# Start-up credits for the semaphores of the general (fallback) attention path

A Trainium2 kernel in raw Bass, reviewed for correctness before it was run.

## The reference

~~~python
import numpy as np
import jax
import jax.numpy as jnp
def _softmax(x, axis=-1):
    return jax.nn.softmax(x, axis=axis)
def _gelu(x):
    return jax.nn.gelu(x, approximate=True)
def _silu(x):
    return jax.nn.silu(x)
def _sigmoid(x):
    return jax.nn.sigmoid(x)
def _layernorm(x, axis=-1, eps=1e-05):
    m = jnp.mean(x, axis=axis, keepdims=True)
    v = jnp.var(x, axis=axis, keepdims=True)
    return (x - m) / jnp.sqrt(v + eps)
def _scatter_add(tgt, idx, src, axis=0):
    return tgt.at[idx].add(src)
def _segment_sum(src, seg, n):
    return jax.ops.segment_sum(src, seg, n)
kernel_name = 'mk_gnn_ffn_d1_gnn_r8_b69f6c'
def setup_inputs(seed: int=0):
    np.random.seed(seed)
    _w = jnp.asarray
    def _rec_inputs():
        import jax
        import jax.numpy as jnp
        _gk = jax.random.key(seed)
        x = 3.789e-05 + 1 * jax.random.normal(jax.random.fold_in(_gk, 1), (6250, 256), jnp.float32)
        _s = jax.random.randint(jax.random.fold_in(_gk, 2), (50000,), 0, 6250, jnp.int32)
        _d = jax.random.randint(jax.random.fold_in(_gk, 3), (50000,), 0, 6250, jnp.int32)
        _loop = jnp.arange(6250, dtype=jnp.int32)
        src = jnp.concatenate([_s, _d, _loop])
        dst = jnp.concatenate([_d, _s, _loop])
        _o = jnp.argsort(dst, stable=True)
        src = src[_o]
        dst = dst[_o]
        edge_attr3_1x1 = jax.random.uniform(jax.random.fold_in(_gk, 12), (106250, 1, 1), jnp.float32, 0.0, 0.999998)
        return (x, src, dst, edge_attr3_1x1)
    x, src, dst, edge_attr3_1x1 = _rec_inputs()
    def _L0_gnn_setup():
        import jax, jax.numpy as jnp
        import numpy as np
        N, F_IN, H, OUT, E = (4000, 256, 4, 64, 64000)
        NEG_SLOPE = 0.2
        key = jax.random.key(seed)
        ks = jax.random.split(key, 7)
        return {'feat': jax.random.normal(ks[0], (N, F_IN), dtype=jnp.float32), 'dist': jax.random.uniform(ks[1], (E, 1, 1), dtype=jnp.float32), 'W': jax.random.normal(ks[2], (F_IN, H * OUT), dtype=jnp.float32) * (1.0 / np.sqrt(F_IN)), 'w_att_src': jax.random.normal(ks[3], (1, H, OUT), dtype=jnp.float32) * 0.1, 'w_att_dst': jax.random.normal(ks[4], (1, H, OUT), dtype=jnp.float32) * 0.1, 'src': jax.random.randint(ks[5], (E,), 0, N, dtype=jnp.int32), 'dst': jax.random.randint(ks[6], (E,), 0, N, dtype=jnp.int32)}
    _L0_gnn_all = _L0_gnn_setup()
    _L0_gnn_in = {k: v for k, v in _L0_gnn_all.items() if k in ('W', 'w_att_src', 'w_att_dst')}
    del _L0_gnn_all
    def _L0_ffn_setup():
        import jax, jax.numpy as jnp
        import numpy as np
        BN_EPS = 0.001
        def _bn(h, g, b, m, v):
            return g * (h - m) * jax.lax.rsqrt(v + BN_EPS) + b
        key = jax.random.key(seed)
        ks = jax.random.split(key, 8)
        B, F, Df = (256, 64, 256)
        E, H, D = (8, 256, 256)
        s1 = 1.0 / np.sqrt(Df)
        s2 = 1.0 / np.sqrt(H)
        return {'x': jax.random.normal(ks[0], (B, F, Df), jnp.float32), 'Wr': jax.random.normal(ks[1], (Df, E), jnp.float32) * s1, 'br': jnp.zeros((E,), jnp.float32), 'W1': jax.random.normal(ks[2], (E, Df, H), jnp.float32) * s1, 'b1': jnp.zeros((E, H), jnp.float32), 'g1': jnp.ones((E, H), jnp.float32), 'be1': jnp.zeros((E, H), jnp.float32), 'm1': jnp.zeros((E, H), jnp.float32), 'v1': jnp.ones((E, H), jnp.float32), 'W2': jax.random.normal(ks[3], (E, H, H), jnp.float32) * s2, 'b2': jnp.zeros((E, H), jnp.float32), 'g2': jnp.ones((E, H), jnp.float32), 'be2': jnp.zeros((E, H), jnp.float32), 'm2': jnp.zeros((E, H), jnp.float32), 'v2': jnp.ones((E, H), jnp.float32), 'Wo': jax.random.normal(ks[4], (E, H, D), jnp.float32) * s2, 'bo': jnp.zeros((E, D), jnp.float32)}
    _L0_ffn_all = _L0_ffn_setup()
    _L0_ffn_in = {k: v for k, v in _L0_ffn_all.items() if k in ('Wr', 'br', 'W1', 'b1', 'g1', 'be1', 'm1', 'v1', 'W2', 'b2', 'g2', 'be2', 'm2', 'v2', 'Wo', 'bo')}
    del _L0_ffn_all
    return {'x': x, 'src': src, 'dst': dst, 'edge_attr3_1x1': edge_attr3_1x1, 'L0_gnn_W': _L0_gnn_in['W'], 'L0_gnn_w_att_src': _L0_gnn_in['w_att_src'], 'L0_gnn_w_att_dst': _L0_gnn_in['w_att_dst'], 'L0_ffn_Wr': _L0_ffn_in['Wr'], 'L0_ffn_br': _L0_ffn_in['br'], 'L0_ffn_W1': _L0_ffn_in['W1'], 'L0_ffn_b1': _L0_ffn_in['b1'], 'L0_ffn_g1': _L0_ffn_in['g1'], 'L0_ffn_be1': _L0_ffn_in['be1'], 'L0_ffn_m1': _L0_ffn_in['m1'], 'L0_ffn_v1': _L0_ffn_in['v1'], 'L0_ffn_W2': _L0_ffn_in['W2'], 'L0_ffn_b2': _L0_ffn_in['b2'], 'L0_ffn_g2': _L0_ffn_in['g2'], 'L0_ffn_be2': _L0_ffn_in['be2'], 'L0_ffn_m2': _L0_ffn_in['m2'], 'L0_ffn_v2': _L0_ffn_in['v2'], 'L0_ffn_Wo': _L0_ffn_in['Wo'], 'L0_ffn_bo': _L0_ffn_in['bo']}
def reference(x, src, dst, edge_attr3_1x1, L0_gnn_W, L0_gnn_w_att_src, L0_gnn_w_att_dst, L0_ffn_Wr, L0_ffn_br, L0_ffn_W1, L0_ffn_b1, L0_ffn_g1, L0_ffn_be1, L0_ffn_m1, L0_ffn_v1, L0_ffn_W2, L0_ffn_b2, L0_ffn_g2, L0_ffn_be2, L0_ffn_m2, L0_ffn_v2, L0_ffn_Wo, L0_ffn_bo):
    import jax
    import jax.numpy as jnp
    def _L0_gnn_ref(feat, dist, W, w_att_src, w_att_dst, src, dst):
        import jax, jax.numpy as jnp
        import numpy as np
        N, F_IN, H, OUT, E = (4000, 256, 4, 64, 64000)
        NEG_SLOPE = 0.2
        n = feat.shape[0]
        ft = (feat @ W).reshape(n, H, OUT)
        e_src = jnp.sum(ft * w_att_src, axis=-1, keepdims=True)
        e_dst = jnp.sum(ft * w_att_dst, axis=-1, keepdims=True)
        e = e_src[src] + e_dst[dst]
        e = jnp.where(e >= 0, e, NEG_SLOPE * e)
        emax = jax.ops.segment_max(e, dst, num_segments=n)
        ex = jnp.exp(e - emax[dst])
        denom = jax.ops.segment_sum(ex, dst, num_segments=n)
        a = ex / denom[dst] * dist
        m = ft[src] * a
        out = jax.ops.segment_sum(m, dst, num_segments=n)
        return out.reshape(n, H * OUT)
    def _L0_ffn_ref(x, Wr, br, W1, b1, g1, be1, m1, v1, W2, b2, g2, be2, m2, v2, Wo, bo):
        import jax, jax.numpy as jnp
        import numpy as np
        BN_EPS = 0.001
        def _bn(h, g, b, m, v):
            return g * (h - m) * jax.lax.rsqrt(v + BN_EPS) + b
        feat = jnp.mean(x, axis=0)
        w = jax.nn.softmax(feat @ Wr + br, axis=-1)
        h = jnp.einsum('bfd,edh->bfeh', x, W1) + b1
        h = jax.nn.relu(_bn(h, g1, be1, m1, v1))
        h = jnp.einsum('bfeh,ehk->bfek', h, W2) + b2
        h = jax.nn.relu(_bn(h, g2, be2, m2, v2))
        y = jnp.einsum('bfeh,ehd->bfed', h, Wo) + bo
        return jnp.einsum('bfed,fe->bfd', y, w)
    x = x + _L0_gnn_ref(_layernorm(x, axis=-1), edge_attr3_1x1, L0_gnn_W, L0_gnn_w_att_src, L0_gnn_w_att_dst, src, dst)
    x = x + _L0_ffn_ref(_layernorm(x, axis=-1)[None], L0_ffn_Wr, L0_ffn_br, L0_ffn_W1, L0_ffn_b1, L0_ffn_g1, L0_ffn_be1, L0_ffn_m1, L0_ffn_v1, L0_ffn_W2, L0_ffn_b2, L0_ffn_g2, L0_ffn_be2, L0_ffn_m2, L0_ffn_v2, L0_ffn_Wo, L0_ffn_bo)[0]
    return x
_drawn_inputs = setup_inputs
def setup_inputs(seed=0):
    import zlib
    import numpy as np
    out = dict(_drawn_inputs(seed))
    spreads = {'L0_ffn_br': (0.0, 0.1),
     'L0_ffn_b1': (0.0, 0.325),
     'L0_ffn_g1': (1.0, 0.2),
     'L0_ffn_be1': (0.0, 0.331),
     'L0_ffn_m1': (0.0, 0.322),
     'L0_ffn_v1': (1.0, 0.6),
     'L0_ffn_b2': (0.0, 0.1),
     'L0_ffn_g2': (1.0, 0.2),
     'L0_ffn_be2': (0.0, 0.1),
     'L0_ffn_m2': (0.0, 0.1),
     'L0_ffn_v2': (1.0, 0.569),
     'L0_ffn_bo': (0.0, 0.1)}
    factors = {}
    for name, (base, spread) in spreads.items():
        noise = np.random.default_rng([zlib.crc32(name.encode()), seed]).standard_normal(out[name].shape)
        drawn = base * np.exp(spread * noise) if base else spread * noise
        out[name] = jnp.asarray(drawn.astype(out[name].dtype))
    for name, factor in factors.items():
        out[name] = (out[name] * factor).astype(out[name].dtype)
    return out
~~~

## The kernel before

This version passed the check below.

Parts that the change does not touch are left out, as marked.

~~~python
from contextlib import ExitStack
import concourse.bass as bass
from concourse import mybir
ALU = mybir.AluOpType
ACT = mybir.ActivationFunctionType
AX = mybir.AxisListType
F32 = mybir.dt.float32
I32 = mybir.dt.int32
U32 = mybir.dt.uint32
P = 128
NT = 125
D = 256
KC = D // P
H = 4
DH = D // H
ROW = D + H
ROWX = ROW + H
TE = 18
WIN = P * TE
TH = TE * H
EX = 8
SLOPE = 0.2
LN_EPS = 1e-5
BN_EPS = 1e-3
BIG = 1e37
TINY = 1e-30
RING = 2
ROUTE = 2 * TE * 2 * H
YS = EX + 1
GNN_STEPS = 23
FFN_STEPS = 3
# ... lines 32 to 60 left out
class Chain:
# ... lines 62 to 68 left out
    def settle(self, alone=None):
        self.eng.wait_ge(self.sem, self.base + self.count)
        if alone is not None:
            self.eng.sem_inc(alone, 1)
def gnn_ffn_kernel(nc, x, src, dst, dist, W, att_src, att_dst, Wr, br, W1, b1, g1, be1, m1, v1, W2, b2, g2, be2,
                   m2, v2, Wo, bo, out):
    N = x.shape[0]
    E = src.shape[0]
    TILES = N // NT
    NP = TILES // 2
    EB = E // NT
    assert NP * 2 * NT == N and EB * NT == E and TILES + 1 <= P and NP >= 4
    EPAD = (-(E + WIN)) % P
    PADDED = E + WIN + EPAD
    with ExitStack() as ctx:
        def sb(name, shape, dt=F32):
            return ctx.enter_context(nc.sbuf_tensor(name, shape, dt))
        def bank(name):
            return ctx.enter_context(nc.psum_tensor(name, [P, 512], F32))
        def sem(name):
            return ctx.enter_context(nc.semaphore(name))
        table = nc.dram_tensor("table", [N, ROW], F32, kind="Internal").ap()
        src_pad = nc.dram_tensor("src_pad", [PADDED], I32, kind="Internal").ap()
        dst_pad = nc.dram_tensor("dst_pad", [PADDED + P], I32, kind="Internal").ap()
        dist_pad = nc.dram_tensor("dist_pad", [PADDED], F32, kind="Internal").ap()
        ident = sb("ident", [P, P])
        iota_i = sb("iota_i", [P, NT], I32)
        iota = sb("iota", [P, NT])
        base_i = sb("base_i", [P, TILES], I32)
        base = sb("base", [P, TILES])
        node_i = sb("node_i", [P, TILES], I32)
        node = sb("node", [P, TILES])
        ids_i = sb("ids_i", [P, TILES], I32)
        bound_i = sb("bound_i", [P, 1], I32)
        bound = sb("bound", [P, 1])
# ... lines 104 to 117 left out
        wx = sb("wx", [P, KC, ROWX])
        edst = sb("edst", [P, TILES, H])
        plan_i = sb("plan_i", [1, P + 1], I32)
        gath = sb("gath", [P, RING, 2, TE, ROW])
# ... lines 122 to 179 left out
        setup_done = sem("setup_done")
        passed = sem("passed")
        win_in = [sem("win_in0"), sem("win_in1")]
        dstT_in = sem("dstT_in")
        rows_in = [sem("rows_in0"), sem("rows_in1")]
        esrc_kept = sem("esrc_kept")
        rel_ready, turn_done, turn_kept, seg_done, back_done, back_kept = (
            sem("rel_ready"), sem("turn_done"), sem("turn_kept"), sem("seg_done"), sem("back_done"), sem("back_kept"))
        onehot_ready, onehotT_ready, nodes_done, edm_ready, edge_done = (
            sem("onehot_ready"), sem("onehotT_ready"), sem("nodes_done"), sem("edm_ready"), sem("edge_done"))
        logit_ready, ex_ready, msg_ready, agg_done = (
            sem("logit_ready"), sem("ex_ready"), sem("msg_ready"), sem("agg_done"))
        var_ready, std_ready, xn_ready, xT_done, xT_ready = (
            sem("var_ready"), sem("std_ready"), sem("xn_ready"), sem("xT_done"), sem("xT_ready"))
        route_done, rsub_ready, rexp_ready, gate_ready, gateT_done, gateT_kept = (
            sem("route_done"), sem("rsub_ready"), sem("rexp_ready"), sem("gate_ready"), sem("gateT_done"),
            sem("gateT_kept"))
        h1_done, h1_kept, h2_done, h2_kept, y_done, y_added = (
            sem("h1_done"), sem("h1_kept"), sem("h2_done"), sem("h2_kept"), sem("y_done"), sem("y_added"))
        out_stored = [sem("out_stored0"), sem("out_stored1")]
        table2 = nc.dram_tensor("table2", [N, ROW], F32, kind="Internal").ap()
        CH = -(-E // P)
        gp_rows = gath[:, 0, 0, 0, :]
        gp_acc = gath[:, 0, 0, 1, :]
        gp_res = gath[:, 0, 0, 2, :]
        gp_dst_row = gath[:, 0, 1, 0, 0:P].bitcast(I32)
        gp_away = gath[:, 0, 1, 1, 0:P]
        gp_val = gath[:, 0, 1, 2:4, :].rearrange("p a c -> p (a c)")[:, 0:H * P].rearrange("p (h e) -> p h e", h=H)
        gp_onehot = gath[:, 0, 1, 4, 0:NT]
        gp_onehot_t = gath[:, 0, 1, 5, 0:P]
        gp_nmax, gp_cmax, gp_zmax = (gath[:, 0, 1, 6, i * H:(i + 1) * H] for i in range(3))
        gp_edm = gath[:, 0, 1, 7, 0:2 * H]
        gp_z, gp_l, gp_w, gp_den = (gath[:, 0, 1, 8, i * H:(i + 1) * H] for i in range(4))
        gp_src = sb("gp_src", [P, 1], U32)
        gp_dst = sb("gp_dst", [P, 1], I32)
        gp_dist = sb("gp_dist", [P, 1])
        gp_rel = sb("gp_rel", [P, 1])
        table_ready = sem("table_ready")
        gp_dve = sem("gp_dve")
        max_in, max_rows, sum_in, sum_rows = sem("max_in"), sem("max_rows"), sem("sum_in"), sem("sum_rows")
        max_spread, max_free, tile_go = sem("max_spread"), sem("max_free"), sem("tile_go")
        sum_masks, sum_edge, sum_logit, sum_ex, sum_msg, sum_agg, sum_free = (
            sem("sum_masks"), sem("sum_edge"), sem("sum_logit"), sem("sum_ex"),
            sem("sum_msg"), sem("sum_agg"), sem("sum_free"))
        res_ready, res_stored, gp_tables, gp_plan = sem("res_ready"), sem("res_stored"), sem("gp_tables"), sem("gp_plan")
        MAX_STEPS, SUM_STEPS, TILE_STEPS = 3, 5, 5
        def general(eng, path):
            eng.wait_ge(p_ready, 1)
            flag = eng.value_load(plan_i[0:1, P:P + 1], min_val=0, max_val=2 * P)
            with eng.If(flag > 0):
                path()
        xin = x_res
        xnt = x1
        ft_rows = gath[:, 0, 0, 0:4, :].rearrange("p (r u) c -> p r u c", r=2)
        dst_all = gath[:, 1, 0, :, :].rearrange("p t c -> p (t c)")[:, 0:EB].bitcast(I32)
        dst_prev = gath[:, 1, 1, :, :].rearrange("p t c -> p (t c)")[:, 0:EB].bitcast(I32)
        blk = onehot[:, 0, :, :].rearrange("p t c -> p (t c)")[:, 0:EB].bitcast(I32)
        scr = onehot[:, 1, :, :].rearrange("p t c -> p (t c)")[:, 0:EB]
        scr2 = onehot_t[:, 0, 0:EB]
        att = onehot_t[:, 1, 0:2 * D].rearrange("p (k c) -> p k c", k=2)
        att_prod = onehot_t[:, 1, 2 * D:2 * D + D]
        J = TILES + 1
        blk_i = sb("blk_i", [P, 1], I32)
        plan_cols = sb("plan_cols", [P, 5])
        coarse, fine, startf, blkf, bad1 = (plan_cols[:, i:i + 1] for i in range(5))
        plan_f = sb("plan_f", [1, 3 * P + 1])
        first_dst = sb("first_dst", [P, J])
        x_pairs = x.rearrange("(g u p) d -> g p u d", u=2, p=NT)
        out_pairs = out.rearrange("(g u p) d -> g p u d", u=2, p=NT)
        table_pairs = table.rearrange("(g u p) d -> g p u d", u=2, p=NT)
        block = ctx.enter_context(nc.Block())
        PER_WIN = 16 * 7
        PER_ROWS = 16 * 2 * TE
        @block.sync
        def _(sp):
            sp.dma_start(wx[:, :, 0:D], W.rearrange("(c k) n -> k c n", k=P)).then_inc(attn_in, 16)
            sp.dma_start(att[:, 0, :], att_src.rearrange("a h c -> a (h c)").broadcast_to([P, D])).then_inc(attn_in, 16)
            sp.dma_start(att[:, 1, :], att_dst.rearrange("a h c -> a (h c)").broadcast_to([P, D])).then_inc(attn_in, 16)
            def load_x(g):
                if not g.begins(2):
                    sp.wait_ge(t_norm, g.n * 2 - 2)
                sp.dma_start(xin[0:NT, g.par, :, :], x_pairs[g.n]).then_inc(t_x[g.par], 16)
            load_x(Pair(0, 0))
            load_x(Pair(0, 1))
            sp.wait_ge(fills, 1)
            sp.dma_start(dst_pad[1:1 + E].rearrange("(a b) -> a b", a=NT), dst.rearrange("(a b) -> a b", a=NT)).then_inc(pads_src, 16)
            sp.dma_start(src_pad[0:E].rearrange("(a b) -> a b", a=NT), src.rearrange("(a b) -> a b", a=NT)).then_inc(pads_src, 16)
            sp.dma_start(dist_pad[0:E].rearrange("(a b) -> a b", a=NT),
                         dist.rearrange("(a b) c d -> a (b c d)", a=NT)).then_inc(pads_src, 16)
            sp.dma_start(src_pad[E:E + WIN].rearrange("(a b) -> a b", a=P), pad_fill[:, 0:TE]).then_inc(pads_src, 16)
            sp.dma_start(dist_pad[E:E + WIN].rearrange("(a b) -> a b", a=P).bitcast(I32), pad_fill[:, 0:TE]).then_inc(pads_src, 16)
            sp.dma_start(dst_all[0:NT, :], dst.rearrange("(a b) -> a b", a=NT)).then_inc(p_in, 16)
            sp.wait_ge(fills, 2)
            sp.dma_start(dst_pad[1 + E:1 + E + WIN].rearrange("(a b) -> a b", a=P), neg_fill[:, 0:TE]).then_inc(pads_src, 16)
            sp.dma_start(dst_pad[0:1].rearrange("(a b) -> a b", a=1), neg_fill[0:1, 0:1]).then_inc(pads_src, 16)
            sp.wait_ge(pads_src, 16 * 7)
            sp.dma_start(dst_prev[0:NT, :], dst_pad[0:E].rearrange("(a b) -> a b", a=NT)).then_inc(p_in, 16)
            over_pairs(sp, 2, NP, load_x)
            sp.wait_ge(t_stored[0], 16 * ((NP + 1) // 2))
            sp.wait_ge(t_stored[1], 16 * (NP // 2))
            sp.nop().then_inc(table_ready, 1)
            def path():
                with sp.Fori(0, TILES) as j:
                    sp.wait_ge(res_ready, j + 1)
                    sp.dma_start(table2[bass.ds(j * NT, NT), :], gp_res[0:NT, :]).then_inc(res_stored, 16)
                    sp.wait_ge(res_stored, j * 16 + 16)
                    sp.sem_inc(passed, 1)
                sp.wait_ge(sum_free, TILES * CH)
                sp.dma_start(table.rearrange("(a b) c -> a (b c)", a=NT), table2.rearrange("(a b) c -> a (b c)", a=NT)).then_inc(gp_tables, 16)
                sp.dma_start(src_pad[0:N].rearrange("(p j) -> p j", p=NT), ids_i[0:NT, :]).then_inc(gp_tables, 16)
                sp.dma_start(dst_pad[1:1 + N].rearrange("(p j) -> p j", p=NT), ids_i[0:NT, :]).then_inc(gp_tables, 16)
                sp.dma_start(dst_pad[1 + N:1 + N + WIN].rearrange("(a b) -> a b", a=P), neg_fill[:, 0:TE]).then_inc(gp_tables, 16)
                sp.dma_start(dist_pad[0:N].rearrange("(p j) -> p j", p=NT), ones[0:NT, 0:TILES]).then_inc(gp_tables, 16)
                sp.wait_ge(gp_tables, 16 * 5)
                sp.wait_ge(gp_plan, 1)
            general(sp, path)
            sp.nop().then_inc(setup_done, 1)
            def load_windows(g):
                for u in range(2):
                    first = sp.value_load(plan_i[0:1, bass.ds(g.n * 2 + u, 1)], min_val=0, max_val=E)
                    for buf, dram, off in ((src_win, src_pad.bitcast(U32), 0), (dst_win, dst_pad, 1), (dist_win, dist_pad, 0)):
                        sp.dma_start(buf[:, g.par, u, :], dram[bass.ds(first + off, WIN)].rearrange("(p t) -> p t", t=TE)).then_inc(win_in[g.par], 16)
                sp.dma_start(x_res[0:NT, g.par, :, :], x_pairs[g.n]).then_inc(win_in[g.par], 16)
            def load_dstT(g):
                for u in range(2):
                    first = sp.value_load(plan_i[0:1, bass.ds(g.n * 2 + u, 1)], min_val=0, max_val=E)
                    sp.dma_start(onehot_t[:, u, :].bitcast(I32),
                                 dst_pad[bass.ds(first + 1, WIN)].rearrange("(a t) -> a t", a=1).broadcast_to([P, WIN])).then_inc(dstT_in, 16)
            def store(f):
                sp.wait_ge(y_added, f.n * YS + YS)
                sp.sem_inc(passed, 1)
                sp.dma_start(out_pairs[f.n], x1[0:NT, f.par, :, :]).then_inc(out_stored[f.par], 16)
            load_windows(Pair(0, 0))
            load_dstT(Pair(0, 0))
            load_windows(Pair(0, 1))
            sp.wait_ge(edge_done, 1)
            load_dstT(Pair(0, 1))
            def turn(f):
                sp.wait_ge(agg_done, f.n * 2 + 2)
                sp.wait_ge(xn_ready, f.n * 2 + 2)
                sp.sem_inc(passed, 1)
                load_windows(f + 2)
                sp.wait_ge(edge_done, f.n + 2)
                sp.sem_inc(passed, 1)
                load_dstT(f + 2)
                store(f)
            over_pairs(sp, 0, NP - 2, turn)
            store(Pair(0, NP - 2))
            store(Pair(0, NP - 1))
            sp.wait_ge(out_stored[0], 16 * ((NP + 1) // 2))
            sp.wait_ge(out_stored[1], 16 * (NP // 2))
        @block.gpsimd
        def _(pool):
            pool.memset(ident[:], 1.0).then_inc(consts, 1)
            pool.memset(pad_fill[:], 0).then_inc(fills, 1)
            pool.memset(neg_fill[:], -1).then_inc(fills, 1)
            pool.memset(ones[:], 1.0).then_inc(consts, 1)
            pool.memset(eps_ln[:], LN_EPS).then_inc(consts, 1)
            pool.wait_ge(consts, 3)
            pool.affine_select(out=ident[:], in_=ident[:], compare_op=ALU.is_equal, fill=0.0, base=0,
                               pattern=[[1, P]], channel_multiplier=-1).then_inc(consts, 1)
            pool.iota(iota_i[:], [[1, NT]], base=0, channel_multiplier=0).then_inc(consts, 1)
            pool.iota(base_i[:], [[NT, TILES]], base=0, channel_multiplier=0).then_inc(consts, 1)
            pool.iota(node_i[:], [[NT, TILES]], base=0, channel_multiplier=1).then_inc(consts, 1)
            pool.iota(ids_i[:], [[1, TILES]], base=0, channel_multiplier=TILES).then_inc(consts, 1)
            pool.iota(bound_i[:], [[1, 1]], base=0, channel_multiplier=NT).then_inc(consts, 1)
            pool.wait_ge(p_block, 1)
            pool.indirect_dma_start(blk[0:J, :], None, dst.rearrange("(a b) -> a b", a=NT),
                                    bass.IndirectOffsetOnAxis(blk_i[0:J, 0:1].bitcast(U32), 0)).then_inc(p_fetched, 16)
            def path():
                pool.wait_ge(table_ready, 1)
                with pool.Fori(0, TILES) as j:
                    with pool.Fori(0, CH) as i:
                        pool.wait_ge(max_free, j * CH + i)
                        pool.dma_start(gp_src[:], src_pad[bass.ds(i * P, P)].rearrange("(p a) -> p a", a=1).bitcast(U32)).then_inc(max_in, 16)
                        pool.dma_start(gp_dst_row, dst_pad[bass.ds(i * P + 1, P)].rearrange("(a e) -> a e", a=1).broadcast_to([P, P])).then_inc(max_in, 16)
                        pool.wait_ge(max_in, i * 32 + 32)
                        pool.sem_inc(passed, 1)
                        pool.indirect_dma_start(gp_rows, None, table, bass.IndirectOffsetOnAxis(gp_src[:, 0:1], 0)).then_inc(max_rows, 16)
                    pool.wait_ge(max_free, j * CH + CH)
                    pool.sem_inc(passed, 1)
                    with pool.Fori(0, CH) as i:
                        pool.wait_ge(sum_free, j * CH + i)
                        pool.dma_start(gp_src[:], src_pad[bass.ds(i * P, P)].rearrange("(p a) -> p a", a=1).bitcast(U32)).then_inc(sum_in, 16)
                        pool.dma_start(gp_dst[:], dst_pad[bass.ds(i * P + 1, P)].rearrange("(p a) -> p a", a=1)).then_inc(sum_in, 16)
                        pool.dma_start(gp_dist[:], dist_pad[bass.ds(i * P, P)].rearrange("(p a) -> p a", a=1)).then_inc(sum_in, 16)
                        pool.dma_start(gp_dst_row, dst_pad[bass.ds(i * P + 1, P)].rearrange("(a e) -> a e", a=1).broadcast_to([P, P])).then_inc(sum_in, 16)
                        pool.wait_ge(sum_in, i * 64 + 64)
                        pool.sem_inc(passed, 1)
                        pool.indirect_dma_start(gp_rows, None, table, bass.IndirectOffsetOnAxis(gp_src[:, 0:1], 0)).then_inc(sum_rows, 16)
                    pool.wait_ge(sum_free, j * CH + CH)
                    pool.sem_inc(passed, 1)
                    pool.inc_swdge_sem([max_in, max_rows, sum_in, sum_rows], [32 * CH, 16 * CH, 64 * CH, 16 * CH], mode="sub")
                    pool.nop().then_inc(tile_go, 1)
            general(pool, path)
            pool.wait_ge(setup_done, 1)
            def gather(g):
                pool.wait_ge(win_in[g.par], (g.half + 1) * PER_WIN)
                if not g.begins(2):
                    pool.wait_ge(agg_done, g.n * 2 - 2)
                pool.sem_inc(passed, 1)
                for u in range(2):
                    for t in range(TE):
                        pool.indirect_dma_start(gath[:, g.par, u, t, :], None, table,
                                                bass.IndirectOffsetOnAxis(src_win[:, g.par, u, t:t + 1], 0)
                                                ).then_inc(rows_in[g.par], 16)
            over_pairs(pool, 0, NP, gather, peel=2)
        @block.tensor
        def _(pe):
            pe.wait_ge(consts, 9)
            pe.wait_ge(small_in, 16 * 13)
            for l in range(2):
                mm = pe.transpose(bankC[:, l * 80:l * 80 + 80], bn_rows[0:80, l, :], ident[0:80, 0:80])
            mm.then_inc(bn_turned, 1)
            def turn_x(g):
                pe.wait_ge(t_norm, g.n * 2 + 2)
                if not g.begins(1):
                    pe.wait_ge(t_xT, g.n)
                for u in range(2):
                    for c in range(KC):
                        mm = pe.transpose(bankA[:, (u * KC + c) * NT:(u * KC + c + 1) * NT],
                                          xnt[0:NT, g.par, u, c * P:(c + 1) * P], ident[0:NT, 0:NT])
                mm.then_inc(t_turned, 1)
            def project(g):
                pe.wait_ge(t_xT, g.n + 1)
                if not g.begins(1):
# ... lines 406 to 501 left out
                    pe.wait_ge(h1_kept, f.n * EX + e)
                layer(w1, e, lambda c: xT[:, f.par, c, :, :].rearrange("p u n -> p (u n)"), bankH1).then_inc(h1_done, 1)
            def layer2(f, e):
                pe.wait_ge(h1_kept, f.n * EX + e + 1)
                if e or not f.begins(1):
                    pe.wait_ge(h2_kept, f.n * EX + e)
                layer(w2, e, lambda c: h1[:, c, :, :].rearrange("p u n -> p (u n)"), bankH2).then_inc(h2_done, 1)
            def layer3(f, e):
                pe.wait_ge(h2_kept, f.n * EX + e + 1)
                pe.wait_ge(y_added, f.n * YS + e + 1)
                for u in range(2):
                    for c in range(KC):
                        mm = pe.matmul(bankY[0:NT, u * D:(u + 1) * D], h2[:, c, u, :], wo[:, e * KC + c, :],
                                       start=(c == 0), stop=(c == KC - 1))
                mm.then_inc(y_done, 1)
            def body(f, g):
                attention = {0: lambda: turn_logits(g), 1: lambda: turn_back(g), 2: lambda: to_nodes(g),
                             3: lambda: to_edges(g), 5: lambda: aggregate(g, 0), 6: lambda: aggregate(g, 1),
                             8: lambda: turn_x1(g), 9: lambda: route(g)}
                for s in range(EX + 2):
                    if f is not None:
                        if s < EX:
                            layer1(f, s)
                        if s == 0:
                            turn_gate(f)
                        if s == 1:
                            out_bias(f)
                        if 1 <= s <= EX:
                            layer2(f, s - 1)
                        if s >= 2:
                            layer3(f, s - 2)
                    if g is not None and s in attention:
                        attention[s]()
            def path():
                with pe.Fori(0, TILES) as j:
                    pe.wait_ge(tile_go, j)
                    pe.sem_inc(passed, 1)
                    with pe.Fori(0, CH) as i:
                        pe.wait_ge(max_rows, i * 16 + 16)
                        for h in range(H):
                            mm = pe.matmul(bankA[0:NT, h * P:(h + 1) * P], gp_rows[:, D + h:D + h + 1].broadcast_to([P, NT]),
                                           ident[:, :], start=True, stop=True)
                        mm.then_inc(max_spread, 1)
                    with pe.Fori(0, CH) as i:
                        pe.wait_ge(sum_masks, j * CH + i + 1)
                        pe.matmul(bankB[:, 0:2 * H], gp_onehot_t[0:NT, :], gp_edm[0:NT, :], start=True, stop=True).then_inc(sum_edge, 1)
                        pe.wait_ge(sum_msg, j * CH + i + 1)
                        pe.matmul(bankE[0][0:NT, 0:ROW], gp_onehot[:, :], gp_rows[:, :], start=True, stop=True).then_inc(sum_agg, 1)
            general(pe, path)
            pe.wait_ge(weights_in, 16 * 3)
            body(None, Pair(0, 0))
            over_pairs(pe, 0, NP - 1, lambda f: body(f, f + 1), peel=1)
            body(Pair(0, NP - 1), None)
        @block.scalar
        def _(act):
            act.dma_start(wr[:], Wr.rearrange("(c k) e -> k c e", k=P)).then_inc(small_in, 16)
            act.dma_start(br_row[:], br.rearrange("(a e) -> a e", a=1)).then_inc(small_in, 16)
            act.dma_start(bo_rows[:], bo).then_inc(small_in, 16)
            for l, params in enumerate(((b1, g1, be1, m1, v1), (b2, g2, be2, m2, v2))):
                for i, prm in enumerate(params):
                    act.dma_start(bn_rows[16 * i:16 * i + 16, l, :], prm.rearrange("e (c k) -> (e c) k", k=P)).then_inc(small_in, 16)
            for buf, dram in ((w1, W1), (w2, W2), (wo, Wo)):
                act.dma_start(buf[:], dram.rearrange("e (c k) n -> k (e c) n", k=P)).then_inc(weights_in, 16)
            act.wait_ge(consts, 3)
            def root(g):
                act.wait_ge(t_var, g.n + 1)
                act.activation(std[0:NT, :], mv[0:NT, :, 1], ACT.Sqrt, bias=eps_ln[0:NT, :]).then_inc(t_std, 1)
            def keep_xT(g):
                act.wait_ge(t_turned, g.n + 1)
                if not g.begins(2):
                    act.wait_ge(t_ft, g.n * 2 - 2)
# ... lines 573 to 658 left out
            def path():
                with act.Fori(0, TILES) as j:
                    with act.Fori(0, CH) as i:
                        act.wait_ge(sum_logit, j * CH + i + 1)
                        act.activation(gp_rows[:, D:ROW], gp_l, ACT.Exp).then_inc(sum_ex, 1)
            general(act, path)
            act.wait_ge(bn_ready, 1)
# ... lines 666 to 669 left out
        def _(dve):
# ... lines 671 to 692 left out
            def norm(g):
# ... lines 694 to 697 left out
                own.did(ins)
                own.settle(alone=passed)
                for u in range(2):
                    ins = dve.bn_aggr(mv[0:NT, u, :], stats[0:NT, u, :])
# ... lines 702 to 732 left out
            dve.nop().then_inc(p_row, 1)
            dve.wait_ge(bn_turned, 1)
            own.did(dve.tensor_copy(bn_cols[:].rearrange("p l k c -> p (l k c)"), bankC[:, 0:2 * 5 * EX * KC]))
            own.settle()
            dve.tensor_scalar(bn_cols[:, :, 4, :], bn_cols[:, :, 4, :], BN_EPS, None, ALU.add).then_inc(bn_sum, 1)
            dve.wait_ge(p_flag, 1)
            own.did(dve.tensor_copy(plan_f[:, 0:J], bankH2[0:1, 0:J]))
            own.did(dve.tensor_copy(plan_f[:, P:P + 1], bankH2[0:1, P:P + 1]))
            own.settle()
            own.did(dve.tensor_tensor(plan_f[:, 2 * P:2 * P + TILES], plan_f[:, 1:J], plan_f[:, 0:TILES], ALU.subtract))
            own.settle()
            own.did(dve.tensor_scalar(plan_f[:, 2 * P:2 * P + TILES], plan_f[:, 2 * P:2 * P + TILES], float(WIN), None,
                                      ALU.is_gt))
            own.settle()
            own.did(dve.tensor_reduce(plan_f[:, 3 * P:3 * P + 1], plan_f[:, 2 * P:2 * P + TILES], AX.X, ALU.add))
            own.settle()
            own.did(dve.tensor_tensor(plan_f[:, P:P + 1], plan_f[:, P:P + 1], plan_f[:, 3 * P:3 * P + 1], ALU.add))
            own.settle()
            own.did(dve.tensor_copy(plan_i[:, 0:J], plan_f[:, 0:J]))
            own.did(dve.tensor_copy(plan_i[:, P:P + 1], plan_f[:, P:P + 1]))
            own.settle()
            dve.nop().then_inc(p_ready, 1)
            dve.wait_ge(bn_root, 1)
            own.did(dve.reciprocal(bn_cols[:, :, 4, :], bn_cols[:, :, 4, :]))
            own.did(dve.tensor_tensor(bn_shift[:], bn_cols[:, :, 0, :], bn_cols[:, :, 3, :], ALU.subtract))
            own.settle()
            own.did(dve.tensor_tensor(bn_scale[:], bn_cols[:, :, 1, :], bn_cols[:, :, 4, :], ALU.mult))
            own.settle()
            own.did(dve.tensor_tensor(bn_shift[:], bn_shift[:], bn_scale[:], ALU.mult))
            own.settle()
            own.did(dve.tensor_tensor(bn_shift[:], bn_shift[:], bn_cols[:, :, 2, :], ALU.add))
            own.settle()
            dve.nop().then_inc(bn_ready, 1)
            def path():
                mine = Chain(dve, gp_dve)
                with dve.Fori(0, TILES) as j:
                    dve.wait_ge(tile_go, j)
                    tile_base = j * (CH * (MAX_STEPS + SUM_STEPS) + TILE_STEPS)
                    here = node[0:NT, bass.ds(j, 1)]
                    ed = edst[0:NT, bass.ds(j, 1), :].rearrange("n a h -> n (a h)")
                    mine.start(tile_base)
                    mine.did(dve.memset(gp_nmax[0:NT], -BIG))
                    mine.settle(alone=passed)
                    with dve.Fori(0, CH) as i:
                        mine.start(tile_base + i * MAX_STEPS + 1)
                        dve.wait_ge(max_in, i * 32 + 32)
                        mine.did(dve.tensor_scalar(gp_away[0:NT], gp_dst_row[0:NT], here, -BIG, ALU.not_equal, ALU.mult))
                        dve.wait_ge(max_spread, j * CH + i + 1)
                        mine.settle()
                        mine.did(dve.tensor_tensor(gp_val[0:NT], bankA[0:NT, 0:H * P].rearrange("n (h e) -> n h e", h=H),
                                                   gp_away[0:NT].unsqueeze(1).broadcast_to([NT, H, P]), ALU.add))
                        mine.settle()
                        mine.did(dve.tensor_reduce(gp_cmax[0:NT], gp_val[0:NT], AX.X, ALU.max))
                        mine.settle()
                        dve.tensor_tensor(gp_nmax[0:NT], gp_nmax[0:NT], gp_cmax[0:NT], ALU.max).then_inc(max_free, 1)
                        dve.wait_ge(max_free, j * CH + i + 1)
                    mine.start(tile_base + CH * MAX_STEPS + 1)
                    mine.did(dve.tensor_tensor(gp_zmax[0:NT], gp_nmax[0:NT], ed, ALU.add))
                    dve.tensor_copy(gp_edm[0:NT, 0:H], ed)
                    dve.memset(gp_acc[0:NT], 0.0)
                    mine.settle()
                    mine.did(dve.scalar_tensor_tensor(gp_edm[0:NT, H:2 * H], gp_zmax[0:NT], SLOPE, gp_zmax[0:NT], ALU.mult, ALU.max))
                    mine.settle(alone=passed)
                    with dve.Fori(0, CH) as i:
                        mine.start(tile_base + CH * MAX_STEPS + 3 + i * SUM_STEPS)
                        dve.wait_ge(sum_in, i * 64 + 64)
                        mine.did(dve.tensor_scalar(gp_rel[:], gp_dst[:], base[:, bass.ds(j, 1)], None, ALU.subtract))
                        mine.settle()
                        dve.tensor_scalar(gp_onehot[:], iota[:], gp_rel[:], None, ALU.is_equal)
                        dve.tensor_scalar(gp_onehot_t[0:NT], gp_dst_row[0:NT], here, None, ALU.is_equal).then_inc(sum_masks, 1)
                        dve.wait_ge(sum_edge, j * CH + i + 1)
                        dve.wait_ge(sum_rows, i * 16 + 16)
                        mine.did(dve.tensor_tensor(gp_z, gp_rows[:, D:ROW], bankB[:, 0:H], ALU.add))
                        mine.settle()
                        mine.did(dve.scalar_tensor_tensor(gp_l, gp_z, SLOPE, gp_z, ALU.mult, ALU.max))
                        mine.settle()
                        mine.did(dve.tensor_tensor(gp_l, gp_l, bankB[:, H:2 * H], ALU.subtract))
                        mine.settle()
                        dve.tensor_scalar(gp_l, gp_l, 0.0, None, ALU.min).then_inc(sum_logit, 1)
                        dve.wait_ge(sum_ex, j * CH + i + 1)
                        mine.did(dve.tensor_scalar(gp_w, gp_rows[:, D:ROW], gp_dist[:], None, ALU.mult))
                        mine.settle()
                        rows = gp_rows[:, 0:D].rearrange("e (h c) -> e h c", h=H)
                        dve.tensor_tensor(rows, rows, gp_w.unsqueeze(2).broadcast_to([P, H, DH]), ALU.mult).then_inc(sum_msg, 1)
                        dve.wait_ge(sum_agg, j * CH + i + 1)
                        dve.tensor_tensor(gp_acc[0:NT], gp_acc[0:NT], bankE[0][0:NT, 0:ROW], ALU.add).then_inc(sum_free, 1)
                        dve.wait_ge(sum_free, j * CH + i + 1)
                    mine.start(tile_base + CH * (MAX_STEPS + SUM_STEPS) + 3)
                    mine.did(dve.tensor_scalar(gp_den[0:NT], gp_acc[0:NT, D:ROW], TINY, None, ALU.max))
                    mine.settle()
                    mine.did(dve.reciprocal(gp_den[0:NT], gp_den[0:NT]))
                    mine.settle()
                    dve.wait_ge(res_stored, j * 16)
                    dve.memset(gp_res[0:NT, D:ROW], 0.0)
                    dve.tensor_tensor(gp_res[0:NT, 0:D].rearrange("n (h c) -> n h c", h=H),
                                      gp_acc[0:NT, 0:D].rearrange("n (h c) -> n h c", h=H),
                                      gp_den[0:NT].unsqueeze(2).broadcast_to([NT, H, DH]), ALU.mult).then_inc(res_ready, 1)
                    dve.wait_ge(res_ready, j + 1)
                dve.tensor_copy(plan_i[:, 0:TILES], base_i[0:1, :]).then_inc(gp_plan, 1)
            general(dve, path)
            def shift_dst(g):
                dve.wait_ge(win_in[g.par], (g.half + 1) * PER_WIN)
                for u in range(2):
                    ins = dve.tensor_scalar(rel[:, u, :, :], dst_win[:, g.par, u, :].unsqueeze(2).broadcast_to([P, TE, H]),
                                            base[:, bass.ds(g.n * 2 + u, 1)], None,
                                            ALU.subtract)
                ins.then_inc(rel_ready, 1)
            def segments(g):
                dve.wait_ge(turn_kept, g.n + 1)
                own.did(dve.tensor_tensor(change[:, :, 1:P], turned[:, :, 1, 1:P], turned[:, :, 1, 0:P - 1], ALU.not_equal))
                own.settle()
                own.did(dve.tensor_scalar(reset[:], change[:, :, 0:P], -BIG, None, ALU.mult))
                own.settle()
                for u in range(2):
                    ins = dve.tensor_tensor_scan(scan[:, u, :], reset[:, u, :], turned[:, u, 0, :], -BIG, ALU.add, ALU.max)
                own.did(ins)
                own.settle()
                dve.tensor_tensor(scan_end[:], scan[:], change[:, :, 1:P + 1], ALU.mult).then_inc(seg_done, 1)
            def make_onehot(g):
                if not g.begins(1):
                    dve.wait_ge(agg_done, g.n * 2)
                for u in range(2):
                    ins = dve.tensor_tensor(onehot[:, u, :, :], iota[:].unsqueeze(1).broadcast_to([P, TE, NT]),
                                            rel[:, u, :, 0:1].broadcast_to([P, TE, NT]), ALU.is_equal)
                ins.then_inc(onehot_ready, 1)
            def make_onehot_t(g):
                dve.wait_ge(dstT_in, g.n * 32 + 32)
                for u in range(2):
# ... lines 861 to 899 left out
            def residual(g, u):
# ... lines 901 to 913 left out
                own.did(dve.bn_stats(stats[0:NT, u, :], x1[0:NT, g.par, u, :]))
                own.settle(alone=passed)
                dve.bn_aggr(mv[0:NT, u, :], stats[0:NT, u, :]).then_inc(var_ready, 1)
            def norm1(g, u):
# ... lines 918 to 986 left out
INS = ["x", "src", "dst", "edge_attr3_1x1", "L0_gnn_W", "L0_gnn_w_att_src", "L0_gnn_w_att_dst", "L0_ffn_Wr", "L0_ffn_br",
       "L0_ffn_W1", "L0_ffn_b1", "L0_ffn_g1", "L0_ffn_be1", "L0_ffn_m1", "L0_ffn_v1", "L0_ffn_W2", "L0_ffn_b2",
       "L0_ffn_g2", "L0_ffn_be2", "L0_ffn_m2", "L0_ffn_v2", "L0_ffn_Wo", "L0_ffn_bo"]
def kernel(**inputs):
# ... lines 991 to 995 left out
    for name in INS:
        a = np.ascontiguousarray(inputs[name])
        arrays[f"in_{name}"] = a
        args.append(nc.dram_tensor(f"in_{name}", a.shape, mybir.dt.from_np(a.dtype), kind="ExternalInput").ap())
    out = nc.dram_tensor("out", arrays["in_x"].shape, F32, kind="ExternalOutput").ap()
# ... lines 1001 to 1003 left out
~~~

## The change

The fallback path for graphs whose node tiles do not fit a fixed edge window hands buffers between engines through counting semaphores, and its first waits were for zero. The change gives `tile_go`, `max_free` and `sum_free` one opening credit from the engine that owns each, so that every wait asks for a positive count set by an engine already inside the path. It adds `res_free`, through which SP tells VectorE that the result row may be overwritten, in place of VectorE's wait on the store's own DMA semaphore. The arithmetic and the data movement stay as they were.

~~~diff
--- before.py
+++ after.py
@@ -216,12 +216,13 @@
         gp_rel = sb("gp_rel", [P, 1])
         table_ready = sem("table_ready")
         gp_dve = sem("gp_dve")
         max_in, max_rows, sum_in, sum_rows = sem("max_in"), sem("max_rows"), sem("sum_in"), sem("sum_rows")
-        max_spread, max_free, tile_go = sem("max_spread"), sem("max_free"), sem("tile_go")
-        sum_masks, sum_edge, sum_logit, sum_ex, sum_msg, sum_agg, sum_free = (
+        max_spread = sem("max_spread")
+        max_free, sum_free, tile_go, res_free = sem("max_free"), sem("sum_free"), sem("tile_go"), sem("res_free")
+        sum_masks, sum_edge, sum_logit, sum_ex, sum_msg, sum_agg = (
             sem("sum_masks"), sem("sum_edge"), sem("sum_logit"), sem("sum_ex"),
-            sem("sum_msg"), sem("sum_agg"), sem("sum_free"))
+            sem("sum_msg"), sem("sum_agg"))
         res_ready, res_stored, gp_tables, gp_plan = sem("res_ready"), sem("res_stored"), sem("gp_tables"), sem("gp_plan")
         MAX_STEPS, SUM_STEPS, TILE_STEPS = 3, 5, 5
         def general(eng, path):
             eng.wait_ge(p_ready, 1)
@@ -278,14 +279,15 @@
             sp.wait_ge(t_stored[0], 16 * ((NP + 1) // 2))
             sp.wait_ge(t_stored[1], 16 * (NP // 2))
             sp.nop().then_inc(table_ready, 1)
             def path():
+                sp.sem_inc(res_free, 1)
                 with sp.Fori(0, TILES) as j:
                     sp.wait_ge(res_ready, j + 1)
                     sp.dma_start(table2[bass.ds(j * NT, NT), :], gp_res[0:NT, :]).then_inc(res_stored, 16)
                     sp.wait_ge(res_stored, j * 16 + 16)
-                    sp.sem_inc(passed, 1)
-                sp.wait_ge(sum_free, TILES * CH)
+                    sp.sem_inc(res_free, 1)
+                sp.wait_ge(sum_free, TILES * CH + 1)
                 sp.dma_start(table.rearrange("(a b) c -> a (b c)", a=NT), table2.rearrange("(a b) c -> a (b c)", a=NT)).then_inc(gp_tables, 16)
                 sp.dma_start(src_pad[0:N].rearrange("(p j) -> p j", p=NT), ids_i[0:NT, :]).then_inc(gp_tables, 16)
                 sp.dma_start(dst_pad[1:1 + N].rearrange("(p j) -> p j", p=NT), ids_i[0:NT, :]).then_inc(gp_tables, 16)
                 sp.dma_start(dst_pad[1 + N:1 + N + WIN].rearrange("(a b) -> a b", a=P), neg_fill[:, 0:TE]).then_inc(gp_tables, 16)
@@ -347,28 +349,29 @@
             pool.indirect_dma_start(blk[0:J, :], None, dst.rearrange("(a b) -> a b", a=NT),
                                     bass.IndirectOffsetOnAxis(blk_i[0:J, 0:1].bitcast(U32), 0)).then_inc(p_fetched, 16)
             def path():
                 pool.wait_ge(table_ready, 1)
+                pool.sem_inc(tile_go, 1)
                 with pool.Fori(0, TILES) as j:
                     with pool.Fori(0, CH) as i:
-                        pool.wait_ge(max_free, j * CH + i)
+                        pool.wait_ge(max_free, j * CH + i + 1)
                         pool.dma_start(gp_src[:], src_pad[bass.ds(i * P, P)].rearrange("(p a) -> p a", a=1).bitcast(U32)).then_inc(max_in, 16)
                         pool.dma_start(gp_dst_row, dst_pad[bass.ds(i * P + 1, P)].rearrange("(a e) -> a e", a=1).broadcast_to([P, P])).then_inc(max_in, 16)
                         pool.wait_ge(max_in, i * 32 + 32)
                         pool.sem_inc(passed, 1)
                         pool.indirect_dma_start(gp_rows, None, table, bass.IndirectOffsetOnAxis(gp_src[:, 0:1], 0)).then_inc(max_rows, 16)
-                    pool.wait_ge(max_free, j * CH + CH)
+                    pool.wait_ge(max_free, j * CH + CH + 1)
                     pool.sem_inc(passed, 1)
                     with pool.Fori(0, CH) as i:
-                        pool.wait_ge(sum_free, j * CH + i)
+                        pool.wait_ge(sum_free, j * CH + i + 1)
                         pool.dma_start(gp_src[:], src_pad[bass.ds(i * P, P)].rearrange("(p a) -> p a", a=1).bitcast(U32)).then_inc(sum_in, 16)
                         pool.dma_start(gp_dst[:], dst_pad[bass.ds(i * P + 1, P)].rearrange("(p a) -> p a", a=1)).then_inc(sum_in, 16)
                         pool.dma_start(gp_dist[:], dist_pad[bass.ds(i * P, P)].rearrange("(p a) -> p a", a=1)).then_inc(sum_in, 16)
                         pool.dma_start(gp_dst_row, dst_pad[bass.ds(i * P + 1, P)].rearrange("(a e) -> a e", a=1).broadcast_to([P, P])).then_inc(sum_in, 16)
                         pool.wait_ge(sum_in, i * 64 + 64)
                         pool.sem_inc(passed, 1)
                         pool.indirect_dma_start(gp_rows, None, table, bass.IndirectOffsetOnAxis(gp_src[:, 0:1], 0)).then_inc(sum_rows, 16)
-                    pool.wait_ge(sum_free, j * CH + CH)
+                    pool.wait_ge(sum_free, j * CH + CH + 1)
                     pool.sem_inc(passed, 1)
                     pool.inc_swdge_sem([max_in, max_rows, sum_in, sum_rows], [32 * CH, 16 * CH, 64 * CH, 16 * CH], mode="sub")
                     pool.nop().then_inc(tile_go, 1)
             general(pool, path)
@@ -533,9 +536,9 @@
                     if g is not None and s in attention:
                         attention[s]()
             def path():
                 with pe.Fori(0, TILES) as j:
-                    pe.wait_ge(tile_go, j)
+                    pe.wait_ge(tile_go, j + 1)
                     pe.sem_inc(passed, 1)
                     with pe.Fori(0, CH) as i:
                         pe.wait_ge(max_rows, i * 16 + 16)
                         for h in range(H):
@@ -764,10 +767,12 @@
             own.settle()
             dve.nop().then_inc(bn_ready, 1)
             def path():
                 mine = Chain(dve, gp_dve)
+                dve.sem_inc(max_free, 1)
+                dve.sem_inc(sum_free, 1)
                 with dve.Fori(0, TILES) as j:
-                    dve.wait_ge(tile_go, j)
+                    dve.wait_ge(tile_go, j + 1)
                     tile_base = j * (CH * (MAX_STEPS + SUM_STEPS) + TILE_STEPS)
                     here = node[0:NT, bass.ds(j, 1)]
                     ed = edst[0:NT, bass.ds(j, 1), :].rearrange("n a h -> n (a h)")
                     mine.start(tile_base)
@@ -784,9 +789,9 @@
                         mine.settle()
                         mine.did(dve.tensor_reduce(gp_cmax[0:NT], gp_val[0:NT], AX.X, ALU.max))
                         mine.settle()
                         dve.tensor_tensor(gp_nmax[0:NT], gp_nmax[0:NT], gp_cmax[0:NT], ALU.max).then_inc(max_free, 1)
-                        dve.wait_ge(max_free, j * CH + i + 1)
+                        dve.wait_ge(max_free, j * CH + i + 2)
                     mine.start(tile_base + CH * MAX_STEPS + 1)
                     mine.did(dve.tensor_tensor(gp_zmax[0:NT], gp_nmax[0:NT], ed, ALU.add))
                     dve.tensor_copy(gp_edm[0:NT, 0:H], ed)
                     dve.memset(gp_acc[0:NT], 0.0)
@@ -815,15 +820,15 @@
                         rows = gp_rows[:, 0:D].rearrange("e (h c) -> e h c", h=H)
                         dve.tensor_tensor(rows, rows, gp_w.unsqueeze(2).broadcast_to([P, H, DH]), ALU.mult).then_inc(sum_msg, 1)
                         dve.wait_ge(sum_agg, j * CH + i + 1)
                         dve.tensor_tensor(gp_acc[0:NT], gp_acc[0:NT], bankE[0][0:NT, 0:ROW], ALU.add).then_inc(sum_free, 1)
-                        dve.wait_ge(sum_free, j * CH + i + 1)
+                        dve.wait_ge(sum_free, j * CH + i + 2)
                     mine.start(tile_base + CH * (MAX_STEPS + SUM_STEPS) + 3)
                     mine.did(dve.tensor_scalar(gp_den[0:NT], gp_acc[0:NT, D:ROW], TINY, None, ALU.max))
                     mine.settle()
                     mine.did(dve.reciprocal(gp_den[0:NT], gp_den[0:NT]))
                     mine.settle()
-                    dve.wait_ge(res_stored, j * 16)
+                    dve.wait_ge(res_free, j + 1)
                     dve.memset(gp_res[0:NT, D:ROW], 0.0)
                     dve.tensor_tensor(gp_res[0:NT, 0:D].rearrange("n (h c) -> n h c", h=H),
                                       gp_acc[0:NT, 0:D].rearrange("n (h c) -> n h c", h=H),
                                       gp_den[0:NT].unsqueeze(2).broadcast_to([NT, H, DH]), ALU.mult).then_inc(res_ready, 1)
~~~

## The check

The check is the build for the chip, then a run in the instruction-level simulator with its race detector on. The run must end, and the outputs must be finite and agree with the reference within bounds. The ways it can end:

A. it passes
B. a data race: two accesses to the same memory (SBUF, PSUM or DRAM) that nothing orders, a PSUM bank conflict among them
C. a semaphore race: a wait that different increments can meet, or an increment or clear that is not ordered with a wait and can change what the wait sees
D. deadlock or hang: instructions wait on each other for ever, whether the build finds the cycle, the simulator stops, or the run times out
E. NaN or inf turns up in an output or on the way
F. wrong values: finite, but they differ from the reference by more than the check allows
G. a read of memory that was never written or still holds another tile's data, or an access out of bounds
H. the build refuses the kernel: no space, an operand or instruction that the hardware rules do not allow, or a check of the builder such as low-precision accumulation
I. the chip stops the program with an error

## The review, before the run

**Is the code reached?** All edits apart from the semaphore declarations sit inside the `path()` functions run by `general`, under `with eng.If(flag > 0)`. The visible part of the flag counts tiles whose edge span exceeds `WIN` = 128·18 = 2304, plus an earlier error count in `plan_f[:, P:P + 1]`. There are 50 tiles of 125 nodes. The mean span is 106250/50 = 2125 and the deviation about 44, so overflow needs about four sigma in one of 50 tiles. `dst` is sorted and in range. The branch is almost certainly skipped. If taken, it would run 50·831 chunks in two passes. The build still sees every line, and the counts are checked below as if it ran.

**`max_free`.** VectorE does `dve.sem_inc(max_free, 1)` once and then one `then_inc` per chunk. After k chunks the value is k+1.
- Pool's `wait_ge(max_free, j * CH + i + 1)` asks for k = j·CH+i, so `gp_src`, `gp_dst_row` and `gp_rows` are rewritten only after the previous chunk.
- VectorE's own wait, `j * CH + i + 2`, covers the chunk it just issued.
- The phase-end wait, `j * CH + CH + 1`, means all chunks of the tile.

All three are right.

**`sum_free`.** The same bias applies to Pool's `+ 1` waits, VectorE's `+ 2` wait and SP's `TILES * CH + 1`. SP rewrites `table` and the pads only after the last chunk. No unbiased wait on `max_free` or `sum_free` remains in the shown paths. PE and ScalarE use `max_rows`, `sum_masks`, `sum_msg` and `sum_logit`, which kept their zero base.

**`tile_go`.** Pool gives one credit after `table_ready` and one per finished tile, following `inc_swdge_sem`. PE and VectorE wait for `j + 1`, meaning j finished tiles. They therefore still see the reset `max_in`, `max_rows`, `sum_in` and `sum_rows`. VectorE now starts tile 0 after `table_ready`, which is stricter than before for scratch inside `gath`.

**`res_free`.** SP gives one credit, then one per store after `sp.wait_ge(res_stored, j * 16 + 16)`. VectorE's `wait_ge(res_free, j + 1)` means j stores have landed before `gp_res` is overwritten. SP's store still waits on `res_ready`. The removed `sem_inc(passed, 1)` is replaced by another `sem_inc` in the same slot, so the wait still has its own instruction to attach to.

**Deadlock.** Each opening credit is given before its owner waits on another engine inside the path, except Pool's wait for `table_ready`. VectorE posts both frees before waiting for `tile_go`. Pool posts `tile_go` before waiting for `max_free`. SP posts `res_free` before `res_ready`. `table_ready` is signalled by SP before its own branch. No cycle appears.

**Semaphore races.** Each changed semaphore has one incrementing engine. VectorE's opening `sem_inc` comes before its first `then_inc` on the same semaphore. That later instruction also depends on Pool having seen the credit, so no wait can be met by the wrong increment. The new name is not shared.

**PSUM and data.** `bankA`, `bankB` and `bankE[0]` keep their handshakes. Shapes, dtypes and numerics are untouched.

**Build.** One semaphore is added. The visible names suggest roughly 95, against the 256 per NeuronCore that the Trainium skill's overview page gives. `sem_inc` was already used on Pool, SP and VectorE. The new register expressions are of the kind used before. VectorE now needs both `j*CH+i+1` and `j*CH+i+2`, while `j + 1` serves three waits and the `j * 16` wait is gone.

**Least trust.** The build deserves the least, through register or semaphore limits that the shown code does not state. After that comes the skipped branch, whose counts this input would not exercise.

Chances: A 93%, B 1%, C 2%, D 1%, E 0.3%, F 0.7%, G 0.5%, H 1.3%, I 0.2%.

Forecast: A

## The result

The version passed the check.

## Which parts matter

Each of these was run through the same check:

- the change without its part at lines 351 to 362 (from `with pool.Fori(0, TILES) as j:`) of the kernel before: passed the check
- the change without its part at lines 768 to 788 (from `with dve.Fori(0, TILES) as j:`) of the kernel before: passed the check

## Why

It passes because the edit, apart from the semaphore declarations, stays inside the bodies that `general` guards with `with eng.If(flag > 0):`, and the runs show that the check did not enter those bodies. The new counts also agree on paper, but that is a reading and no run above exercised them.

**What the part runs decide.** With `CH` = 831, two versions that mix old and new counts also passed. Had the branch been entered, neither would have passed.

- Without the part at lines 351 to 362, Pool posts no opening credit on `tile_go`, while VectorE and PE still execute `wait_ge(tile_go, j + 1)`. In code order Pool raises `tile_go` only at the end of a tile, after its `max_free` waits. VectorE raises `max_free` past its credit of 1 only after its `tile_go` wait. At j = 0 Pool passes chunks 0 and 1 on the old waits for 0 and 1, then waits for 2. VectorE and PE wait for `tile_go` of 1, so nobody moves.
- Without the part at lines 768 to 788, VectorE posts no credit. Pool's first `pool.wait_ge(max_free, j * CH + i + 1)` asks for 1 and stands before the DMAs that raise `max_in`. VectorE's `dve.wait_ge(max_in, i * 32 + 32)` stands before its `then_inc(max_free, 1)`. Each waits for the other.

So `flag` was 0 with this input. It fits the sizes: a tile's mean edge span is 2125 and `WIN` is 2304. The change does not touch the code that computes `plan_i`.

**Why the counts hold when the branch is entered (not run).**

- `max_free`: after the chunk at (j, i) it holds 1 + j·CH + i + 1, which is VectorE's own wait `j * CH + i + 2`. Pool, before reusing `gp_src`, `gp_dst_row` and `gp_rows`, asks for `j * CH + i + 1`, so every earlier chunk is consumed. A missed `+ 1` on Pool would let it overwrite those buffers one chunk early.
- `sum_free`: the bias is the same, up to SP's `sp.wait_ge(sum_free, TILES * CH + 1)`. Left at `TILES * CH`, that wait alone would no longer cover the last chunk, although SP's loop has by then waited for the last `res_ready`, which VectorE raises after it.
- `tile_go`: after j finished tiles it holds j + 1. PE and VectorE thus start tile j, for j > 0, only after Pool has issued the `inc_swdge_sem` that takes back the four DMA counts. An unbiased wait for `j` would let them read the previous tile's counts.
- `res_free`: SP raises it after `sp.wait_ge(res_stored, j * 16 + 16)`. VectorE's `dve.wait_ge(res_free, j + 1)` therefore means j stores have landed before `gp_res` is rewritten.

Each opening credit precedes its owner's waits on other engines inside the path, except Pool's wait for `table_ready`, which SP posts before its branch.

**What is not settled.** No run shows the general path working, before or after the change. The values are large as well: `max_free` ends at 50·831 + 1 = 41551, and no run shown reaches them. The build accepted both mixed versions, so its acceptance says nothing about whether the counts agree.

## On a chip

With inputs that give the same flag, the changed instructions would be skipped on a chip too, so this pass says nothing about them there; that rests on the code and the part runs. If the branch were taken, SP's wait for the full 16 on `res_stored` before `res_free` is what the Trainium skill's DMA page requires for the data to have landed. Whether semaphores and loop registers carry counts such as 41551 is supported by nothing shown.

## The review in hindsight

The forecast was right, and the deciding step was the first paragraph: "The branch is almost certainly skipped." It came from comparing a mean span of 2125 with `WIN` = 2304, about four sigma away. The part runs confirm it, since two versions whose counts cannot work in the branch passed all the same.

The review still counted every biased wait, and those counts agree with the lines. Its argument about `max_free` also holds: VectorE's first `then_inc` needs `max_in`, which needs Pool to have passed the credit.

It also named "the skipped branch, whose counts this input would not exercise" among the places of least trust. It put the build ahead of that. The runs bear out the second place more: the build took the full change and both mixed versions, while the counts remain untested.

## What to carry to other kernels

When an edit lies under a run-time branch, work out from the input sizes whether the check enters it. Here two half-applied versions that would fail inside the branch passed, so a pass was no evidence for the counts. When a semaphore gets an opening credit, find every wait on it on every engine, raise each by that amount, and check that the credit is posted before its owner waits on anyone who needs it. To test a fallback path, use an input that forces its flag.
